# A change to a kernel

A Trainium2 kernel in raw Bass. Each change is traced through the code before it is run; then its result is given, and at the end why.

## The inputs

From the reference program:

~~~python
kernel_name = 'mk_conv_attn_hybrid_d4_conv_nhwc128_r2_65a61b'
~~~

The reference program's inputs, by name, type and shape:

~~~text
x: float32 [2, 32, 32, 64]
L0_conv_w_in: float32 [256, 64]
L0_conv_conv_w: float32 [128, 1, 3, 3]
L0_conv_conv_b: float32 [128]
L0_conv_x_proj_w: float32 [4, 40, 128]
L0_conv_dt_w: float32 [4, 128, 8]
L0_conv_dt_b: float32 [4, 128]
L0_conv_A_logs: float32 [512, 16]
L0_conv_Ds: float32 [512]
L0_conv_ln_w: float32 [128]
L0_conv_ln_b: float32 [128]
L0_conv_w_out: float32 [64, 128]
L1_conv_Wf: float32 [64, 64]
L1_conv_bf: float32 [64]
L1_conv_Wi: float32 [64, 64]
L1_conv_bi: float32 [64]
L1_conv_Wd: float32 [64, 64]
L1_conv_bd: float32 [64]
L1_conv_A_real: float32 [32, 7, 7]
L1_conv_A_imag: float32 [32, 7, 7]
L1_conv_B_real: float32 [32, 7, 7]
L1_conv_B_imag: float32 [32, 7, 7]
L2_attn_w_in: float32 [384, 64]
L2_attn_w_out: float32 [64, 128]
L2_attn_b_out: float32 [64]
L2_attn_ln_w: float32 [64]
L2_ffn_router_w: float32 [64, 8]
L2_ffn_router_b: float32 [8]
L2_ffn_expert_w: float32 [8, 64, 64]
L2_ffn_expert_b: float32 [8, 64]
L3_attn_v_matrix: float32 [4, 8, 1, 64, 64]
L3_attn_q_matrix: float32 [4, 8, 1, 64, 64]
L3_ffn_sigma: float32 [16]
L3_ffn_phi: float32 [2048, 16]
L3_ffn_M_u: float32 [4, 3, 64, 64]
L3_ffn_M_phi_plus: float32 [4, 16, 64, 64]
L3_ffn_M_phi_minus: float32 [4, 16, 64, 64]
L3_ffn_log_weights: float32 [4]
L3_ffn_gumbel: float32 [4]
~~~

## The kernel

This version passes the check below. Parts that the changes do not touch are left out, as marked.

~~~python
from contextlib import ExitStack
import numpy as np
import concourse.bass as bass
from concourse import mybir
F32 = mybir.dt.float32
F32R = mybir.dt.float32r
ALU = mybir.AluOpType
ACT = mybir.ActivationFunctionType
AX = mybir.AxisListType
ADD, SUB, MUL, MAX, MIN = ALU.add, ALU.subtract, ALU.mult, ALU.max, ALU.min
P = 128
B, H, W, C = 2, 32, 32, 64
L = H * W
HALF = L // 2
DI, NS, RANK = 128, 16, 8
DIRS = (1, 2, 3, 0)
ND = len(DIRS)
GROUPS = DI // (P // NS)
UNITS = ND * B * GROUPS
PER = B * GROUPS
C2 = C // 2
KK = 49
T2 = 16
HEADS, DH = 4, 32
QKV = 3 * HEADS * DH
TILES = 8
UN = TILES * B
E = 8
LAYERS, LH = 4, 8
KF = 16
TAPS = 3
TOE = 2 * HALF + 1
SPANS = ((0, 64), (64, 128), (128, 256), (256, 512))
LOG_RATE_MAX, STEP_MIN = 69.0, 1e-28
_o = 0
CONST = {}
for _name, _n in (("ident", P), ("pair", P), ("red", 4 * 32), ("mean", P), ("center", P),
                  ("heads", P), ("split", P), ("merge", 4 * P), ("rank", E), ("sign", 1)):
    CONST[_name] = (_o, _o + _n)
    _o += _n
NCONST = _o
V_CONVB, V_D, V_LNW, V_LNB, V_BF, V_BI, V_BD, NVEC = 0, 1, 5, 6, 7, 9, 11, 13
R_BOUT, R_LNW, R_RB, R_LW, R_GU, NROW = 0, 64, 128, 136, 140, 144
STEPS = {
    "scalar": ("pick_exp", "k_exp", "k_tok_ready", "r_exp", "g_t_ready",
              "w_out_ready", "filters_out"),
    "vector": ("pick_logits", "picked", "x2_ready", "k_max", "ctx_ready",
              "mix_ready", "attn_done", "r_shifted", "gates_ready", "moe_done", "zeroed", "lin_done"),
    "tensor": ("l1_done", "k_done", "k_turned", "ctx_done", "mix_done",
              "attn_out", "router_done", "g_turned", "bias_done", "w_turned", "lin_out",
              "ar_done"),
}
def wait(engine, sem, value):
    if isinstance(value, int) and value <= 0:
        return
    engine.wait_ge(sem, value)
def program(nc, x_cm, consts, vec, rows, sel_c, w_in, conv_w, w_dt, w_bc, par, w_out, w_gate, ab, dft,
            w_qv, w_k, w_attn, w_router, w_expert, b_expert, v_t, q_t, phi, sigma, m_phi, m_u, out):
    with ExitStack() as ctx:
        def sb(name, shape, dtype=F32):
            return ctx.enter_context(nc.sbuf_tensor(name, shape, dtype))
        sems = {}
        def sig(name):
            if name not in sems:
                sems[name] = ctx.enter_context(nc.semaphore(name))
            return sems[name]
        steps_made = {engine: 0 for engine in STEPS}
        def step_of(name):
            return next((engine, names.index(name) + 1) for engine, names in STEPS.items() if name in names)
        def reach(name):
            engine, value = step_of(name)
            steps_made[engine] += 1
            assert steps_made[engine] == value, name
            return sig(engine + "_steps")
        def after(name):
            engine, value = step_of(name)
            return sig(engine + "_steps"), value
        ps = ctx.enter_context(nc.psum_tensor("ps", [P, 8, HALF], F32))
        def banks(a, n=2):
            return ps[:, a:a + n, :].rearrange("p a n -> p (a n)")
        cst = sb("cst", [P, NCONST])
# ... lines 82 to 87 left out
        def con(name):
            return cst[:, CONST[name][0]:CONST[name][1]]
        ident = con("ident")
# ... lines 91 to 95 left out
        AREA = 36 * L + KF
        area = sb("area", [P, AREA])
        cut = [0]
        def take(n):
            a = cut[0]
            cut[0] += n
            assert cut[0] <= AREA, cut
            return area[:, a:a + n]
# ... lines 104 to 128 left out
        xn1, sp_f, sp_i, sp_r, sp_a, sp_x, sp_d, sp_o, sp_v, sp_m, sp_n, sp_s = (take(L) for _ in range(12))
# ... lines 130 to 136 left out
        ln_c, ln_q, xn, xn_t = take(L), take(L), take(L), take(L)
# ... lines 138 to 148 left out
        b_exp_sb = take(UN * C)
# ... lines 150 to 153 left out
        gates = take(6 * P)
# ... lines 155 to 160 left out
        w_ar = take(4 * TAPS * P).rearrange("p (g a m) -> p g a m", g=4, a=TAPS)
        y_back = ln_q
# ... lines 163 to 179 left out
        phi_dram = nc.dram_tensor("phi_scaled", [2 * KF, 640], F32)
        def chainer(engine, sem):
            count = [0]
            def link(ins, hold=True):
                count[0] += 1
                ins.then_inc(sem, 1)
                if hold:
                    engine.wait_ge(sem, count[0])
            return link
        HEAD = 8
        def scan_loop(engine, slot):
            for s in range(HEAD):
                slot(0, s)
            with engine.Fori(0, ND - 1) as k:
                for s in range(HEAD, PER):
                    slot(k, s)
                for s in range(HEAD):
                    slot(k + 1, s)
            for s in range(HEAD, PER):
                slot(ND - 1, s)
        def split_slot(k, s):
            b, i = divmod(s, GROUPS)
            return B * k + b, b, i
        def following(k, b):
            return (k, 1) if b == 0 else (k + 1, 0)
        def ends(k, b):
            return isinstance(k, int) and k == ND - 1 and b == B - 1
        def image_half(u):
            b, h = divmod(u, 2)
            return b, h, slice(h * HALF, (h + 1) * HALF)
        def in_image_order(b, d, h):
            if d == 1:
                return xs[:, b, 1, ::-1][:, h * HALF:(h + 1) * HALF]
            grid = xs[:, b, d, :].rearrange("p (w h) -> p h w", w=W)
            if d == 2:
                grid = grid[:, ::-1, ::-1]
            return grid[:, 16 * h:16 * h + 16, :]
        centered_bank = (6, 7, 2, 3)
        var_bank = (0, 1, 4, 5)
        POOL_COLS = 160
        def recurrence(engine, link, cols):
            def pairs(t):
                return t.rearrange("p (r n) -> p r n", r=2)[:, :, cols]
            width = cols.stop - cols.start
            f, i, r, x, d, o, v, m, n = (pairs(t) for t in (sp_f, sp_i, sp_r, sp_x, sp_d, sp_o, sp_v, sp_m, sp_n))
            s, lg = pairs(sp_s), pairs(sp_a)
            def both(t):
                return t.unsqueeze(1).broadcast_to([P, 2, width])
            def tt(out, a, b, op, hold=True):
                link(engine.tensor_tensor(out, a, b, op), hold)
            engine.wait_ge(sig("x_out"), 1)
# ... lines 231 to 238 left out
                ins.then_inc(sig("relu_out"), 1)
            engine.wait_ge(sig("relu_out"), 1)
            engine.wait_ge(sig("gates_out"), 2)
            tt(v, r, lg, ADD)
            engine.wait_ge(sig("gates_out"), 4)
            tt(v, v, i, MUL, False)
            tt(d, both(spec[:, 0, cols]), f, MUL, False)
            tt(o, ai2[:, :, cols], f, MUL)
            tt(v, v, m, MUL)
            for level in range(4):
                tt(m, d, v, MUL, False)
                tt(n, o, v[:, ::-1, :], MUL)
                tt(m, m, n, ADD)
                tt(v, v, m, ADD, level == 3)
                if level < 3:
                    tt(s[:, 0, :], d[:, 0, :], d[:, 1, :], ADD, False)
                    tt(s[:, 1, :], o[:, 0, :], o[:, 1, :], MUL, False)
                    tt(n, d, d, MUL)
                    tt(o, o, both(s[:, 0, :]), MUL, False)
                    tt(d, n, both(s[:, 1, :]), ADD)
        def units(t):
            return t.rearrange("p (u c) -> p u c", u=UN)
        def over(t, n):
            return t.unsqueeze(2).broadcast_to([P, t.shape[1], n])
        tok_flat = tok[:].rearrange("p j n -> p (j n)")
        st_sum, st_var, st_rstd, st_dif = (small[:, a:a + UN] for a in (64, 80, 96, 112))
        bn = small[:, 256:352].rearrange("p (u s) -> p u s", u=UN)
        def norm_dve(dve, link, n, src, dst):
            for u in range(UN):
                ins = dve.bn_stats(bn[:, u, :], units(src)[:, u, :])
            link(ins)
            dve.tensor_tensor(st_sum, bn[:, :, 1], bn[:, :, 4], ADD)
            link(dve.tensor_tensor(st_dif, bn[:, :, 1], bn[:, :, 4], SUB), False)
            link(dve.tensor_tensor(st_var, bn[:, :, 2], bn[:, :, 5], ADD))
            link(dve.tensor_tensor(st_dif, st_dif, st_dif, MUL))
            dve.scalar_tensor_tensor(st_var, st_dif, C / 4, st_var, MUL, ADD).then_inc(sig("norm_var"), 1)
            link(dve.scalar_tensor_tensor(units(ln_c), over(st_sum, C), -0.5, units(src), MUL, ADD))
            dve.wait_ge(sig("norm_rstd"), n)
            dve.tensor_tensor(units(dst), units(ln_c), over(st_rstd, C), MUL).then_inc(sig("normed"), 1)
        def norm_act(act, link, n):
            act.wait_ge(sig("norm_var"), n)
            link(act.activation(st_rstd, st_var, ACT.Ln, bias=eps5[:], scale=1.0 / C))
            act.activation(st_rstd, st_rstd, ACT.Exp, scale=-0.5).then_inc(sig("norm_rstd"), 1)
        def filtered(engine, k, a, s):
            wait(engine, sig("convolved"), 2 * k + s + 1)
            if s == 0 and (not isinstance(k, int) or k >= 2):
                engine.wait_ge(sig("mixed"), k - 1)
            b = 0 if engine is nc.scalar else 1
            dst, src = filt[64 * s:64 * s + 64, a, b, :], banks(2 + 2 * s)[64 * b:64 * b + 64]
            if b == 0:
                engine.activation(dst, src, ACT.Copy).then_inc(sig("filtered_0"), 1)
            else:
                engine.tensor_copy(dst, src).then_inc(sig("filtered_1"), 1)
        def filter_loop(engine, split_rows):
            def pair_of(k0, more):
                for a in range(2):
                    for s in range(2):
                        filtered(engine, k0 + a, a, s)
                    if more:
                        split_rows(k0 + 2 + a, a)
            pair_of(0, True)
            with engine.Fori(1, KF // 2 - 1) as pair:
                pair_of(2 * pair, True)
            pair_of(KF - 2, False)
        def copy_g(engine, l, copy, src):
            b = 0 if engine is nc.vector else 1
            engine.wait_ge(sig("g_done"), l + 1)
            own = slice(64 * b, 64 * b + 64)
            extra = () if b == 0 else (ACT.Copy,)
            for row in range(2):
                at = slice(64 * row, 64 * row + 64)
                copy(g_two[at, b, at], src[own, own], *extra)
            copy(g_sb[own, own], src[own, own], *extra).then_inc(sig(f"g_ready_{b}"), 1)
        block = ctx.enter_context(nc.Block())
        @block.sync
        def _(sp):
            def load(name, dst, src):
                sp.dma_start(dst, src).then_inc(sig(name), 16)
            load("x_in", x_res[:], x_cm)
            load("w_in_in", w_in_sb, w_in)
            load("pair_in", cst[:, 0:2 * P], consts[:, 0:2 * P])
            load("conv_w_in", convw_b, conv_w.broadcast_to([P, 9 * DI]))
            load("vecs_in", vecs[:], vec)
            load("par_in", par_sb[:], par)
            load("w_dt_in", w_dt_sb, w_dt)
            load("w_bc_in", w_all[:, :, 1:3, :], w_bc)
            load("ab_in", ab_sb, ab)
            load("dft_in", dft_sb[0:2 * KK, :, :], dft)
            load("sel_in", sel_in, sel_c)
            load("consts_in", cst[:, 2 * P:], consts[:, 2 * P:])
            load("rows_in", rowb[:], rows.broadcast_to([P, NROW]))
            load("filters_in", phi_sb, phi)
            load("filters_in", sig_sb[:, 0:1], sigma)
            load("out_gate_in", w_out_sb[:], w_out)
            load("out_gate_in", w_gate_sb[:], w_gate)
            sp.wait_ge(sig("phi_scaled"), 1)
            sp.dma_start(phi_dram.ap(), phi_sb).then_inc(sig("phi_out"), 16)
            def restack(n, b):
                for what, (ready, parts) in enumerate((("delta_split", (ta, te)), ("u_split", (tu, tw)))):
                    wait(sp, sig(ready), n + 1)
                    if what == 0:
                        wait(sp, sig("steps_spread"), GROUPS * (n - 1))
                    for part, src in enumerate(parts):
                        for half in range(2):
                            sp.dma_start(stack[64 * part:64 * part + 64, b, what, half, :].bitcast(F32),
                                         src[64 * half:64 * half + 64]).then_inc(sig("stacked"), 16)
            for n in range(B * ND):
                restack(n, n % B)
            sp.wait_ge(sig("l0_half"), 2)
            for i in range(4):
                load("m_in", m_in[i], m_phi[:, i])
            load("linear_weights_in", v_sb, v_t)
            load("linear_weights_in", q_sb, q_t)
            sp.wait_ge(sig("dve_recurred"), 1)
            sp.wait_ge(sig("pool_recurred"), 1)
            load("token_weights_in", w_qv_sb, w_qv)
            load("token_weights_in", w_k_sb, w_k)
            load("token_weights_in", w_attn_sb, w_attn)
            load("token_weights_in", w_rt_sb, w_router)
            load("token_weights_in", w_exp_sb, w_expert)
            load("token_weights_in", b_exp_sb, b_expert)
            sp.wait_ge(sig("m_added"), 4)
            load("ar_in", ar_in, m_u)
            sp.wait_ge(*after("attn_done"))
            sp.wait_ge(sig("phi_out"), 16)
            for odd, cols in ((0, HALF), (1, HALF + 1)):
                src = bass.AP(phi_dram, 640 * odd + 1 - odd, [[1, P], [2 * 640, KF], [1, cols]])
                sp.dma_start(toep[:, :, odd * HALF:odd * HALF + cols], src).then_inc(sig("toep_in"), 16)
            for h in range(2):
                sp.wait_ge(sig("out_ready"), h + 1)
                sp.dma_start(out[:, h * HALF:(h + 1) * HALF], fin[:, h * HALF:(h + 1) * HALF]).then_inc(sig("stored"), 16)
            sp.wait_ge(sig("stored"), 32)
# ... lines 371 to 388 left out
            def rest(n):
                wait(pool, sig("w_rest"), n + 1)
                pool.tensor_tensor(te, te, tw, ADD).then_inc(sig("rest_ready"), 1)
            def low(n):
                wait(pool, sig("delta_high"), n + 1)
                pool.tensor_tensor(high(te), tz, ta, SUB).then_inc(sig("delta_split"), 1)
# ... lines 395 to 416 left out
            def of_span(g):
                return w_seg.rearrange("p k (g e) -> p k g e", g=4)[:, :, g, :]
# ... lines 419 to 443 left out
            def weights(k, a):
                if not isinstance(k, int) or k >= 2:
                    pool.wait_ge(sig("mixed"), k - 1)
                pool.tensor_copy(w_work[:, a:a + 1, :], w_seg[:, bass.ds(k, 1), :]).then_inc(sig("w_work_set"), 1)
# ... lines 448 to 454 left out
        def _(act):
# ... lines 456 to 475 left out
            def set_weights(k):
                act.activation(w_now.unsqueeze(1), w_all[:, bass.ds(k, 1), :, :],
                               ACT.Copy).then_inc(sig("w_now_set"), 1)
                act.activation(bias_now[:].unsqueeze(1), par_sb[:, bass.ds(k, 1), 16:17],
                               ACT.Copy).then_inc(sig("bias_set"), 1)
            def set_rates(k):
                wait(act, sig("decayed"), PER * k)
                act.activation(par_now[:].unsqueeze(1), par_sb[:, bass.ds(k, 1), 0:16],
                               ACT.Copy).then_inc(sig("rates_set"), 1)
# ... lines 485 to 545 left out
            def conv_out(b):
                act.wait_ge(sig("conv_done"), b + 1)
                act.activation(xs[:, b, 3, :], banks(0), ACT.Silu,
                               bias=vecs[:, V_CONVB:V_CONVB + 1]).then_inc(sig("xc_ready"), 1)
            def gate_out(b):
                act.wait_ge(sig("z_done"), b + 1)
                act.activation(z_gate[:, b, :], banks(6), ACT.Silu).then_inc(sig("z_ready"), 1)
# ... lines 553 to 582 left out
            def square(u):
                b, h, cols = image_half(u)
                act.wait_ge(sig("y_centered"), u + 1)
                act.activation(squares[b][:, cols], ps[:, centered_bank[u], :], ACT.Square).then_inc(sig("y_squares"), 1)
            def root(u):
                b, h, cols = image_half(u)
                act.wait_ge(sig("y_var"), u + 1)
                link(act.activation(squares[b][:, cols], ps[:, var_bank[u], :], ACT.Ln, bias=eps5[:]))
                act.activation(squares[b][:, cols], squares[b][:, cols], ACT.Exp, scale=-0.5).then_inc(sig("y_rstd"), 1)
            def affine(u):
                b, h, cols = image_half(u)
                act.wait_ge(sig("y_normed"), u + 1)
                act.activation(ysum[b][:, cols], ysum[b][:, cols], ACT.Identity, bias=vecs[:, V_LNB:V_LNB + 1],
                               scale=vecs[:, V_LNW:V_LNW + 1]).then_inc(sig("y_affine"), 1)
# ... lines 597 to 601 left out
            act.activation(small[:, 5:6], small[:, 4:5], ACT.Exp, scale=-0.5).then_inc(sig("gn_rstd"), 1)
            def pairs(t):
                return t.rearrange("p (r n) -> p r n", r=2)
            act.wait_ge(sig("gates_done"), 2)
# ... lines 606 to 614 left out
                act.wait_ge(sig("gates_done"), 3 + g)
                for r in range(2):
                    bias = small[:, 26 + r:27 + r] if col is None else vecs[:, col + r:col + r + 1]
                    ins = act.activation(pairs(dst)[:, r, :], ps[:, 2 * g + r, :], ACT.Sigmoid, bias=bias)
                ins.then_inc(sig("gates_out"), 1)
            act.preload_act_table_set("natural_log_exp_and_others")
            act.wait_ge(sig("m_in"), 64)
            act.wait_ge(*after("picked"))
            for i in range(4):
                for s in range(2):
                    at = 56 + 4 * s + i
                    act.activation(m_in[i][:, s], m_in[i][:, s], ACT.Copy,
                                   scale=small[:, at:at + 1]).then_inc(sig("m_weighted"), 1)
            def to_tokens(n, dst, first=2):
                act.wait_ge(sig("turned"), n)
                act.activation(dst, banks(first), ACT.Copy).then_inc(sig("turned_out"), 1)
            to_tokens(1, tok_flat)
            norm_act(act, link, 1)
            to_tokens(2, xn_t, 0)
# ... lines 634 to 636 left out
            def v_and_q(h):
                act.wait_ge(sig("qv_done"), h + 1)
                act.activation(v_tok[:, h * L:(h + 1) * L], banks(2), ACT.Copy).then_inc(sig("v_out"), 1)
                act.wait_ge(sig("q_shifted"), h + 1)
                act.activation(q_e[:, h * L:(h + 1) * L], q_e[:, h * L:(h + 1) * L], ACT.Exp).then_inc(sig("q_exp"), 1)
            v_and_q(0)
            act.wait_ge(*after("k_turned"))
            act.activation(k_tok, ps[:, 4:8, :].rearrange("p a n -> p (a n)"), ACT.Copy).then_inc(reach("k_tok_ready"), 1)
            v_and_q(1)
            for h in range(2):
                act.wait_ge(sig("q_turned"), h + 1)
                act.activation(q_t_sb[:, h * L:(h + 1) * L], banks(2 * h), ACT.Copy).then_inc(sig("q_t_ready"), 1)
            norm_act(act, link, 2)
            norm_act(act, link, 3)
            to_tokens(3, xn_t, 0)
            act.wait_ge(*after("r_shifted"))
            act.activation(gates[:, 0:P], gates[:, 0:P], ACT.Exp).then_inc(reach("r_exp"), 1)
            act.wait_ge(*after("g_turned"))
            act.activation(gates[:, 5 * P:6 * P], ps[:, 3, 0:P], ACT.Copy).then_inc(reach("g_t_ready"), 1)
            norm_act(act, link, 4)
            to_tokens(4, xn_t, 0)
            act.wait_ge(*after("zeroed"))
            copy_g(act, 0, act.activation, ps[:, 2, 0:P])
            for l in range(LAYERS):
                act.wait_ge(sig("t_done"), l + 1)
                act.activation(t_sb, ps[:, 3, :], ACT.Copy).then_inc(sig("t_out"), 1)
                act.wait_ge(sig("wt_done"), l + 1)
                act.activation(wt_sb, ps[:, 6, 0:P], ACT.Copy).then_inc(sig("wt_out"), 1)
                if l == 0:
                    act.wait_ge(sig("ar_in"), 16)
# ... lines 667 to 669 left out
                if l < LAYERS - 1:
                    copy_g(act, l + 1, act.activation, ps[:, 7, 0:P])
            act.wait_ge(*after("w_turned"))
            act.activation(wt_sb, ps[:, 6, 0:P], ACT.Copy).then_inc(reach("w_out_ready"), 1)
            def toep_high(k, a):
                if not isinstance(k, int) or k >= 2:
                    act.wait_ge(sig("convolved"), 2 * k - 2)
                act.activation(toep_hl[:, a, 0:1, :], toep[:, bass.ds(k, 1), :], ACT.Copy).then_inc(sig("toep_high"), 1)
            act.wait_ge(sig("toep_in"), 32)
            for a in range(2):
                toep_high(a, a)
            norm_act(act, link, 5)
            act.wait_ge(sig("normed"), 5)
            act.activation(xn_hl[:, 0, :], xn, ACT.Copy).then_inc(sig("xn_high"), 1)
            act.wait_ge(sig("turned"), 5)
            for t in range(2):
                act.activation(u_t[:, t, 1:HALF + 1].rearrange("p (q n) -> p q n", q=4),
                               banks(0).rearrange("p (q t n) -> p t q n", q=4, t=2)[:, t, :, ::-1],
                               ACT.Copy).then_inc(sig("u_t_ready"), 1)
            filter_loop(act, toep_high)
            act.wait_ge(sig("mixed"), KF)
            act.wait_ge(*after("ar_done"))
            act.activation(y_back.rearrange("p (t g n) -> p (t g) n", t=4, g=2)[:, :, ::-1],
                           banks(0).rearrange("p (g n) -> p g n", n=P), ACT.Copy).then_inc(reach("filters_out"), 1)
        @block.vector
        def _(dve):
            link = chainer(dve, sig("dve_step"))
            pair_ps = ps[:, 7, 0:2]
            def group_norm(x, n):
                for h in range(2):
                    link(dve.bn_stats(small[:, 8 + 6 * h:14 + 6 * h], x[:, h * HALF:(h + 1) * HALF]))
                dve.bn_aggr(small[:, 0:2], small[:, 8:20]).then_inc(sig("gn_stats"), 1)
                dve.wait_ge(sig("gn_pair"), n)
                link(dve.tensor_copy(small[:, 20:22], pair_ps))
                link(dve.tensor_tensor(small[:, 2:3], small[:, 0:1], small[:, 20:21], SUB))
                dve.scalar_tensor_tensor(small[:, 3:4], small[:, 2:3], small[:, 2:3], small[:, 21:22],
                                         MUL, ADD).then_inc(sig("gn_var"), 1)
                dve.wait_ge(sig("gn_rstd"), n)
# ... lines 708 to 744 left out
            def finish_soft(n, k, b, step):
                if step == 0:
                    wait(dve, sig("tz_ready"), n + 1)
                    wait(dve, sig("log_ready"), n + 1)
                    dve.scalar_tensor_tensor(tz, tz, STEP_MIN, ta, MAX, ADD).then_inc(sig("soft_sum"), 1)
                elif step == 1:
                    wait(dve, sig("soft_sum"), n + 1)
                    wait(dve, sig("rest_ready"), n + 1)
                    dve.tensor_tensor(tz, tz, te, ADD).then_inc(sig("delta_ready"), 1)
                elif step == 2:
                    wait(dve, sig("delta_ready"), n + 1)
                    dve.tensor_tensor(tw.unsqueeze(1), tz.unsqueeze(1),
                                      xs[:, b, bass.ds(k, 1), :], MUL).then_inc(sig("u_ready"), 1)
                elif step == 3:
                    wait(dve, sig("u_high"), n + 1)
                    dve.tensor_tensor(high(tw), tw, tu, SUB).then_inc(sig("u_split"), 1)
            def drive_unit(n, b, i):
                if i == 0:
                    wait(dve, sig("b_ready"), n + 1)
                wait(dve, sig("drives_spread"), GROUPS * n + i + 1)
                wait(dve, sig("scanned"), GROUPS * n + i - 3)
                dve.tensor_tensor(drive[:, i % 4, :], banks(2), b_rep[:, b, :], MUL).then_inc(sig("driven"), 1)
            def slot(k, s):
                n, b, i = split_slot(k, s)
# ... lines 769 to 771 left out
                elif not ends(k, b):
                    drive_unit(n + 1, nb, 0)
                wait(dve, sig("decayed"), GROUPS * n + i + 1)
                wait(dve, sig("driven"), GROUPS * n + i + 1)
                wait(dve, sig("summed"), 4 * n + i // 4 - 1)
                dve.tensor_tensor_scan(state[:, i % 8, :], decay[:, i % 2, :], drive[:, i % 4, :], 0.0,
                                       MUL, ADD).then_inc(sig("scanned"), 1)
                if i in (6, 7, 8, 10) and not ends(k, b):
                    finish_soft(n + 1, nk, nb, {6: 0, 7: 1, 8: 2, 10: 3}[i])
                if isinstance(k, int) and k == ND - 1 and s == GROUPS + 5:
                    dve.wait_ge(sig("summed"), 4 * (B * ND - 1))
                    dve.scalar_tensor_tensor(ysum[0], xs[:, 0, 3, :], small[:, 24:25], banks(4),
                                             MUL, ADD).then_inc(sig("y_last"), 1)
            def scan_orders(b):
                dve.wait_ge(sig("xc_ready"), b + 1)
                nat = xs[:, b, 3, :]
                turned_grid = nat.rearrange("p (h w) -> p w h", h=H)
                dve.tensor_copy(xs[:, b, 0, :].rearrange("p (w h) -> p w h", w=W), turned_grid)
                dve.tensor_copy(xs[:, b, 1, :], nat[:, ::-1])
                dve.tensor_copy(xs[:, b, 2, :].rearrange("p (w h) -> p w h", w=W),
                                turned_grid[:, ::-1, ::-1]).then_inc(sig("orders_ready"), 1)
# ... lines 793 to 810 left out
            for i in (GROUPS - 2, GROUPS - 1):
                dve.wait_ge(sig("scanned"), UNITS)
                dve.tensor_tensor(state[:, i % 8, :], state[:, i % 8, :], c_rep[:, 1, :],
                                  MUL).then_inc(sig("weighed_last"), 1)
            dve.wait_ge(sig("y_free"), B * (ND - 1) + 1)
            dve.wait_ge(sig("summed"), 4 * B * ND)
            for h in range(2):
                _, _, cols = image_half(2 + h)
# ... lines 819 to 825 left out
            def normalise(u):
                b, h, cols = image_half(u)
                dve.wait_ge(sig("y_rstd"), u + 1)
                dve.tensor_tensor(ysum[b][:, cols], ps[:, centered_bank[u], :], (te, tw)[b][:, cols],
                                  MUL).then_inc(sig("y_normed"), 1)
            def gate(u):
                b, h, cols = image_half(u)
                dve.wait_ge(sig("y_affine"), u + 1)
                dve.tensor_tensor(ysum[b][:, cols], ysum[b][:, cols], z_gate[:, b, cols], MUL).then_inc(sig("y_gated"), 1)
# ... lines 835 to 857 left out
            def q_half(h):
                st = small[:, 136 + 32 * h:168 + 32 * h]
                rep = st.rearrange("p (u h) -> p u h", u=8).unsqueeze(3).broadcast_to([P, 8, HEADS, DH])
                return st, rep, q_e[:, h * L:(h + 1) * L].rearrange("p (u h d) -> p u h d", u=8, h=HEADS)
# ... lines 862 to 879 left out
            def row(col, n=C):
                return rowb[:, col:col + n].unsqueeze(1).broadcast_to([P, UN, n])
            dve.wait_ge(*after("attn_out"))
            link(dve.tensor_tensor(units(xn), units(banks(6)), row(R_BOUT), ADD))
            norm_dve(dve, link, 2, xn, xn_t)
# ... lines 885 to 891 left out
            ranks = rank.unsqueeze(1).broadcast_to([P, UN, E])
            dve.wait_ge(*after("router_done"))
            link(dve.tensor_tensor(lg, ps[:, 2, 0:P].rearrange("p (u e) -> p u e", u=UN), row(R_RB, E), ADD))
            link(dve.tensor_reduce(top, lg, AX.X, MAX))
            dve.tensor_tensor(lg, lg, over(top, E), SUB).then_inc(reach("r_shifted"), 1)
            dve.wait_ge(*after("r_exp"))
            def first_best(dst, src, best):
                link(dve.tensor_reduce(best, src, AX.X, MAX))
                link(dve.tensor_tensor(dst, src, over(best, E), ALU.is_equal))
                link(dve.tensor_tensor(dst, dst, ranks, MUL))
                link(dve.tensor_reduce(den, dst, AX.X, MAX))
                link(dve.tensor_tensor(dst, dst, over(den, E), ALU.is_equal))
# ... lines 904 to 918 left out
                dve.tensor_tensor(prods[u % 4].rearrange("p (e c) -> p e c", e=E),
                                  ps[:, 4 + u % 4, :].rearrange("p (e c) -> p e c", e=E),
                                  g2[:, u, :].unsqueeze(2).broadcast_to([P, E, C]), MUL).then_inc(sig("weighted"), 1)
                if u % 2 == 1:
                    dve.wait_ge(sig("weighted"), u)
                    dve.tensor_reduce(units(xn)[:, u - 1, :], prods[(u - 1) % 4].rearrange("p (e c) -> p c e", e=E),
                                      AX.X, ADD).then_inc(sig("even_sum"), 1)
            dve.wait_ge(sig("even_sum"), UN // 2)
            dve.wait_ge(sig("odd_sum"), UN // 2)
            link(dve.tensor_tensor(tok_flat, tok_flat, xn, ADD))
            dve.wait_ge(*after("bias_done"))
            link(dve.tensor_tensor(tok_flat, tok_flat, banks(0), ADD))
            dve.sem_inc(reach("moe_done"), 1)
            norm_dve(dve, link, 4, tok_flat, xn)
            dve.memset(is_sb, 0.0)
            dve.memset(g_sb, 0.0)
            dve.memset(g_two, 0.0).then_inc(reach("zeroed"), 1)
            dve.wait_ge(*after("zeroed"))
            copy_g(dve, 0, dve.tensor_copy, ps[:, 2, 0:P])
            for l in range(LAYERS):
                dve.wait_ge(sig("s_done"), l + 1)
# ... lines 940 to 942 left out
                    ins = dve.scalar_tensor_tensor(is_sb[r, r], ps[r, 4, r], 1.0 / (L * LH), con("ident")[r, r],
                                                   MUL, ADD)
# ... lines 945 to 949 left out
            def toep_low(k, a):
                dve.wait_ge(sig("toep_high"), k + 1)
                dve.tensor_tensor(toep_hl[:, a, 1:2, :], toep[:, bass.ds(k, 1), :],
                                  toep_hl[:, a, 0:1, :].bitcast(F32), SUB).then_inc(sig("toep_low"), 1)
            for a in range(2):
                toep_low(a, a)
            dve.wait_ge(*after("lin_out"))
            link(dve.tensor_tensor(tok_flat, tok_flat, banks(0), ADD))
            dve.sem_inc(reach("lin_done"), 1)
            norm_dve(dve, link, 5, tok_flat, xn)
            dve.wait_ge(sig("xn_high"), 1)
            dve.tensor_tensor(xn_hl[:, 1, :], xn, xn_hl[:, 0, :].bitcast(F32), SUB).then_inc(sig("xn_low"), 1)
            filter_loop(dve, toep_low)
            for h in range(2):
                dve.wait_ge(sig("out_turned"), h + 1)
                dve.tensor_tensor(fin[:, h * HALF:(h + 1) * HALF], tok_flat[:, h * HALF:(h + 1) * HALF],
                                  ps[:, 2 + h, :], ADD).then_inc(sig("out_ready"), 1)
        @block.tensor
        def _(pe):
            def half(ap, h):
                return ap[:, h * HALF:(h + 1) * HALF]
            def keep_busy(n):
                for _ in range(n):
                    pe.matmul(ps[:, 7, :], ident, cst[:, 0:HALF], start=True, stop=True)
            def pair_mean(n):
                pe.wait_ge(sig("gn_stats"), n)
                pe.matmul(ps[:, 7, 0:2], con("pair"), small[:, 0:2], start=True, stop=True).then_inc(sig("gn_pair"), 1)
            pe.wait_ge(sig("pair_in"), 16)
            pair_mean(1)
# ... lines 979 to 983 left out
            def convolution(b, h):
                for t in range(9):
                    dy, dx = divmod(t, 3)
                    for part in range(2):
                        mm = pe.matmul(ps[:, h, :], front_hl[:, part, t * DI:(t + 1) * DI],
                                       pads[b][:, 16 * h + dy:16 * h + dy + 16, dx:dx + W],
                                       start=(t + part == 0), stop=(t + part == 9))
                if h == 1:
                    mm.then_inc(sig("conv_done"), 1)
            def gate(b):
                for h in range(2):
                    for part in range(2):
                        mm = pe.matmul(ps[:, 6 + h, :], front_hl[:, part, 10 * DI:11 * DI],
                                       pads[b][:, 16 * h + 1:16 * h + 17, 1:1 + W], start=(part == 0), stop=(part == 1))
                mm.then_inc(sig("z_done"), 1)
            def project(n, k, b, what, h):
                if h == 0:
                    if what == 0:
                        wait(pe, sig("w_now_set"), k + 1)
                        wait(pe, sig("c_ready"), n)
                    else:
                        wait(pe, sig(("abs_ready", "b_ready")[what - 1]), n + 1)
                mm = pe.matmul(ps[:, 6 + h, :].unsqueeze(1), w_now[:, what, :],
                               xs[:, b, bass.ds(k, 1), h * HALF:(h + 1) * HALF], start=True, stop=True)
                if h == 1:
                    mm.then_inc(sig("projected"), 1)
            def spread(n, b, i):
                u = GROUPS * n + i
                if i == 0:
                    wait(pe, sig("stacked"), 128 * (n + 1))
                j, v = i % 4, i // 4
                for what, used, spread_out in ((1, "driven", "drives_spread"), (0, "decayed", "steps_spread")):
                    wait(pe, sig(used), u)
                    for h in range(2):
                        mm = pe.matmul(ps[:, 2 * what + h, :], sel[:, 4 * (j % 2) + v, :],
                                       stack[:, b, what, j // 2, h * HALF:(h + 1) * HALF],
                                       start=True, stop=True)
                    mm.then_inc(sig(spread_out), 1)
# ... lines 1022 to 1035 left out
            def center_first(step):
                term, h = divmod(step, 2)
                if step == 0:
                    pe.wait_ge(sig("c_ready"), B * ND)
                    pe.wait_ge(sig("y_free"), B * (ND - 1))
                if step == 6:
                    pe.wait_ge(sig("y_last"), 1)
                src = in_image_order(0, term, h) if term < 3 else half(ysum[0], h)
                mm = pe.matmul(ps[:, centered_bank[h], :], con("center"), src, start=(term == 0), stop=(term == 3))
                if term == 3:
                    mm.then_inc(sig("y_centered"), 1)
# ... lines 1047 to 1050 left out
                def free():
                    if ends(k, b):
                        pe.wait_ge(sig("y_last"), 1)
                    else:
                        wait(pe, sig("y_free"), n + 1)
# ... lines 1056 to 1098 left out
            def center(u):
                b, h, cols = image_half(u)
                pe.wait_ge(sig("y_ready"), h + 1)
                pe.matmul(ps[:, centered_bank[u], :], con("center"), ysum[b][:, cols],
                          start=True, stop=True).then_inc(sig("y_centered"), 1)
            def variance(u):
                b, h, cols = image_half(u)
                pe.wait_ge(sig("y_squares"), u + 1)
                pe.matmul(ps[:, var_bank[u], :], con("mean"), (te, tw)[b][:, cols],
                          start=True, stop=True).then_inc(sig("y_var"), 1)
            def project_out(u):
                b, h, cols = image_half(u)
                pe.wait_ge(sig("y_gated"), u + 1)
                mm = pe.matmul(ps[64 * b:64 * b + 64, h, :], w_out_sb[:], ysum[b][:, cols], start=True, stop=True)
                if b == 1:
                    mm.then_inc(sig("l0_half"), 1)
# ... lines 1115 to 1133 left out
            def turn(src, bank):
                for j in range(TILES):
                    mm = pe.transpose(ps[:, bank + j // 4, (j % 4) * P:(j % 4 + 1) * P], src(j), ident)
                mm.then_inc(sig("turned"), 1)
            def tile(t):
                return lambda j: t[:, j * P:(j + 1) * P]
# ... lines 1140 to 1150 left out
            def queries_and_values(h):
                for j in range(4 * h, 4 * h + 4):
                    for what in range(2):
                        mm = pe.matmul(ps[:, 2 * what + j % 4 // 2, j % 2 * 256:(j % 2 + 1) * 256], tile(xn_t)(j),
                                       w_qv_sb[:, what * 256:(what + 1) * 256], start=True, stop=True)
                mm.then_inc(sig("qv_done"), 1)
# ... lines 1157 to 1176 left out
            pe.wait_ge(*after("ctx_ready"))
            pe.matmul(ps[:, 5, 0:C], ctx_m, w_attn_sb, start=True, stop=True).then_inc(reach("mix_done"), 1)
            pe.wait_ge(*after("mix_ready"))
            for h in range(2):
                pe.wait_ge(sig("q_t_ready"), h + 1)
                for u in range(8):
                    mm = pe.matmul(ps[:, 6 + h, u * C:(u + 1) * C], tile(q_t_sb)(8 * h + u), mix_m,
                                   start=True, stop=True)
            mm.then_inc(reach("attn_out"), 1)
            pe.wait_ge(sig("normed"), 3)
            turn(tile(xn), 0)
            pe.wait_ge(sig("turned_out"), 3)
            for j in range(TILES):
                mm = pe.matmul(ps[:, 2, j * 16:(j + 1) * 16], tile(xn_t)(j), w_rt_sb, start=True, stop=True)
            mm.then_inc(reach("router_done"), 1)
            for u in range(UN):
                if u == 4:
                    pe.wait_ge(*after("gates_ready"))
                    pe.transpose(ps[:, 3, 0:P], gates[:, P:2 * P], ident).then_inc(reach("g_turned"), 1)
                if u >= 4:
                    pe.wait_ge(sig("weighted"), u - 3)
                pe.matmul(ps[:, 4 + u % 4, :], tile(xn_t)(u // B), w_exp_sb[:, (u % B) * 512:(u % B + 1) * 512],
                          start=True, stop=True).then_inc(sig("expert_done"), 1)
            pe.wait_ge(*after("g_t_ready"))
            for h in range(2):
                mm = pe.matmul(ps[:, h, :], gates[:, 5 * P:6 * P], half(b_exp_sb, h), start=True, stop=True)
            mm.then_inc(reach("bias_done"), 1)
            pe.wait_ge(sig("normed"), 4)
            for j in range(TILES):
                mm = pe.matmul(ps[:, 2, 0:P], tile(xn)(j), tile(xn)(j), start=(j == 0), stop=(j == TILES - 1))
            mm.then_inc(sig("g_done"), 1)
            turn(tile(xn), 0)
            pe.wait_ge(sig("linear_weights_in"), 32)
            for l in range(LAYERS):
                for b in range(B):
# ... lines 1212 to 1222 left out
                if l < LAYERS - 1:
                    pe.matmul(ps[:, 5, 0:P], g_sb, is_sb, start=True, stop=True).then_inc(sig("gs_done"), 1)
                wait(pe, sig("wt_out"), l)
                pe.matmul(ps[:, 6, 0:P], is_sb, wt_sb if l else ident, start=True, stop=True).then_inc(sig("wt_done"), 1)
                if l < LAYERS - 1:
                    pe.wait_ge(sig("gs_out"), l + 1)
                    pe.matmul(ps[:, 7, 0:P], is_sb, u_sb, start=True, stop=True).then_inc(sig("g_done"), 1)
            pe.wait_ge(sig("wt_out"), LAYERS)
            pe.transpose(ps[:, 6, 0:P], wt_sb, ident).then_inc(reach("w_turned"), 1)
            pe.wait_ge(*after("w_out_ready"))
            pe.wait_ge(sig("turned_out"), 4)
            for j in range(TILES):
                mm = pe.matmul(ps[:, j // 4, (j % 4) * P:(j % 4 + 1) * P], tile(xn_t)(j), wt_sb, start=True, stop=True)
            mm.then_inc(reach("lin_out"), 1)
            pe.wait_ge(sig("normed"), 5)
            turn(tile(xn), 0)
            pe.wait_ge(sig("xn_low"), 1)
            def convolve(k, a, s):
                if s == 0:
                    pe.wait_ge(sig("toep_low"), k + 1)
                if not isinstance(k, int) or k >= 1:
                    for b in range(B):
                        pe.wait_ge(sig(f"filtered_{b}"), 2 * k + s - 1)
                for t in range(2):
                    for q in range(4):
                        n, first, j = HALF - P * q, (0 if s == 0 else HALF + t), 2 * q + (t ^ s)
                        for i, (x_part, row_part) in enumerate(((0, 0), (0, 1), (1, 0))):
                            mm = pe.matmul(ps[:, 2 + 2 * s + t, P * q:HALF], xn_hl[:, x_part, j * P:(j + 1) * P],
                                           toep_hl[:, a, row_part, first:first + n],
                                           start=(q + i == 0), stop=(q == 3 and i == 2))
                mm.then_inc(sig("convolved"), 1)
            def mix(k, a, first=False):
                pe.wait_ge(sig("w_work_set"), k + 1)
                for b in range(B):
                    pe.wait_ge(sig(f"filtered_{b}"), 2 * k + 2)
                for g in (3, 2, 1, 0):
                    lo, hi = SPANS[g]
                    for b in range(B):
                        mm = pe.matmul(
                            ps[64 * b:64 * b + 64, lo // 256, :].rearrange(
                                "p (t n) -> p t n", t=2)[:, :, lo % 256:lo % 256 + hi - lo],
                            w_work[:, a, g * C:(g + 1) * C],
                            filt[:, a, b, :].rearrange("p (t n) -> p t n", t=2)[:, :, lo:hi],
                            start=first and g >= 2, stop=False, skip_group_check=True)
                mm.then_inc(sig("mixed"), 1)
            convolve(0, 0, 0)
            convolve(0, 0, 1)
            convolve(1, 1, 0)
            pe.wait_ge(sig("u_t_ready"), 2)
            mix(0, 0, True)
            convolve(1, 1, 1)
            with pe.Fori(1, KF // 2) as pair:
                convolve(2 * pair, 0, 0)
                mix(2 * pair - 1, 1)
                convolve(2 * pair, 0, 1)
                convolve(2 * pair + 1, 1, 0)
                mix(2 * pair, 0)
                convolve(2 * pair + 1, 1, 1)
            mix(KF - 1, 1)
            pe.wait_ge(sig("ar_added"), 4)
            pe.wait_ge(sig("u_t_zero"), 1)
            for g in (3, 2, 1, 0):
                lo, hi = SPANS[g]
                bank, at = lo // 256, lo % 256
                out_v = ps[:, bank, :].rearrange("p (t n) -> p t n", t=2)[:, :, at:at + hi - lo]
                for a, dst, src in ((0, out_v, u_t[:, :, 1 + lo:1 + hi]), (2, out_v, u_t[:, :, lo:hi]),
                                    (1, out_v[:, 0, :], u_t[:, 1, lo:hi]), (1, out_v[:, 1, :], u_t[:, 0, 1 + lo:1 + hi])):
                    mm = pe.matmul(dst, w_ar[:, g, a, :], src, start=False, stop=(g % 2 == 0 and a == 1),
                                   skip_group_check=True)
            mm.then_inc(reach("ar_done"), 1)
            pe.wait_ge(*after("filters_out"))
            flat = y_back.rearrange("p (h t q n) -> p h t q n", h=2, t=2, q=2)
            for q in range(4):
                for t in range(2):
                    j = 2 * q + t
                    mm = pe.transpose(ps[:, 2 + j // 4, (j % 4) * P:(j % 4 + 1) * P], flat[:, q // 2, t, q % 2, :], ident)
                if q % 2 == 1:
                    mm.then_inc(sig("out_turned"), 1)
def constants():
    c = np.zeros((P, NCONST), np.float32)
    def part(name):
        return c[:, CONST[name][0]:CONST[name][1]]
# ... lines 1305 to 1326 left out
def layouts(i):
    two = lambda a: np.concatenate([a, a], 0)
    d = list(DIRS)
    def blocks(a):
        out = np.zeros((B, C) + a.shape[1:-1] + (B, a.shape[-1]), np.float32)
        for b in range(B):
            out[b, ..., b, :] = a
        return out.reshape((P,) + a.shape[1:-1] + (B * a.shape[-1],))
    def heads(a):
        return a.reshape(LAYERS, 4, 2, C, C).transpose(2, 4, 0, 1, 3).reshape(P, LAYERS, 4, C)
# ... lines 1337 to 1343 left out
    for col, name in ((V_BF, "bf"), (V_BI, "bi"), (V_BD, "bd")):
        vec[:, col:col + 2] = np.tile(i["L1_conv_" + name].reshape(2, C2).T, (4, 1))
# ... lines 1346 to 1386 left out
_OUT = ((P, TILES * P), "float32")
def kernel(**inputs):
    import concourse.bacc as _bacc
    from concourse.bass_utils import run_bass_kernel_spmd as _run
    arrays = {f"in_{k}_dram": np.ascontiguousarray(v) for k, v in
              layouts({k: np.asarray(v) for k, v in inputs.items()}).items()}
    nc = _bacc.Bacc("TRN2", target_bir_lowering=False, num_devices=1)
    args = [nc.dram_tensor(k, a.shape, mybir.dt.from_np(a.dtype), kind="ExternalInput").ap()
            for k, a in arrays.items()]
    out = nc.dram_tensor("out_0_dram", _OUT[0], F32, kind="ExternalOutput").ap()
    program(nc, *args, out)
    got = _run(nc, [arrays], core_ids=[0]).results[0]["out_0_dram"]
    return got[::-1].reshape(P, 4, 2, B, C).transpose(3, 1, 0, 2, 4).reshape(B, H, W, C)
~~~

## The check

Each version is built for the chip and then run in the instruction-level simulator with its race detector on. The run must end, and the outputs must be finite and agree with the reference within bounds. A version can fail by a data race, a semaphore race, a deadlock, NaN or inf, wrong values, a read of memory that it has not written, or a refusal by the build. The simulator fills memory that was never written with NaN and refuses most reads of bytes that still belong to an earlier tile. The race detector takes semaphore waits and drains, with what follows from them, as order. Queue order serves between TensorE's matmuls and transposes, except in the row-tile case below; on another engine it does not order a compute instruction's write after an earlier compute instruction's read, whatever the distance. It also counts as data races, when nothing orders them, two engines on one PSUM bank and 32-partition quadrant, reads included; two matmuls from different row tiles of one tiling mode into one bank and quadrant; and two Pool instructions in which different Q7 cores both read or both write the same 16 partitions, the cores being counted from each operand's start partition. A wait on an engine's compute instruction covers its earlier compute instructions. Most reads of SBUF or PSUM bytes last written under another tensor's name are refused, padding included.

## Change 1, to the kernel above

~~~diff
--- before.py
+++ after.py
@@ -43,12 +43,11 @@
 R_BOUT, R_LNW, R_RB, R_LW, R_GU, NROW = 0, 64, 128, 136, 140, 144
 STEPS = {
     "scalar": ("pick_exp", "k_exp", "k_tok_ready", "r_exp", "g_t_ready",
-              "w_out_ready", "filters_out"),
+              "w_out_ready"),
     "vector": ("pick_logits", "picked", "x2_ready", "k_max", "ctx_ready",
               "mix_ready", "attn_done", "r_shifted", "gates_ready", "moe_done", "zeroed", "lin_done"),
     "tensor": ("l1_done", "k_done", "k_turned", "ctx_done", "mix_done",
-              "attn_out", "router_done", "g_turned", "bias_done", "w_turned", "lin_out",
-              "ar_done"),
+              "attn_out", "router_done", "g_turned", "bias_done", "w_turned", "lin_out"),
 }
 def wait(engine, sem, value):
     if isinstance(value, int) and value <= 0:
@@ -245,6 +244,9 @@
             tt(d, both(spec[:, 0, cols]), f, MUL, False)
             tt(o, ai2[:, :, cols], f, MUL)
             tt(v, v, m, MUL)
+            mine = "diagonal_0" if engine is nc.vector else "diagonal_1"
+            engine.sem_inc(sig(mine), 1)
+            squared = pairs(xn1)
             for level in range(4):
                 tt(m, d, v, MUL, False)
                 tt(n, o, v[:, ::-1, :], MUL)
@@ -252,10 +254,12 @@
                 tt(v, v, m, ADD, level == 3)
                 if level < 3:
                     tt(s[:, 0, :], d[:, 0, :], d[:, 1, :], ADD, False)
-                    tt(s[:, 1, :], o[:, 0, :], o[:, 1, :], MUL, False)
-                    tt(n, d, d, MUL)
+                    tt(s[:, 1, :], o[:, 0, :], o[:, 1, :], MUL)
                     tt(o, o, both(s[:, 0, :]), MUL, False)
-                    tt(d, n, both(s[:, 1, :]), ADD)
+                    engine.wait_ge(sig("squared"), level + 1)
+                    tt(d, squared, both(s[:, 1, :]), ADD)
+                    if level < 2:
+                        engine.sem_inc(sig(mine), 1)
         def units(t):
             return t.rearrange("p (u c) -> p u c", u=UN)
         def over(t, n):
@@ -309,6 +313,15 @@
                 at = slice(64 * row, 64 * row + 64)
                 copy(g_two[at, b, at], src[own, own], *extra)
             copy(g_sb[own, own], src[own, own], *extra).then_inc(sig(f"g_ready_{b}"), 1)
+        def back(engine):
+            engine.wait_ge(sig("mixed"), KF)
+            h = 0 if engine is nc.scalar else 1
+            dst = y_back[:, h * HALF:(h + 1) * HALF].rearrange("p (g n) -> p g n", n=P)[:, :, ::-1]
+            src = ps[:, h, :].rearrange("p (g n) -> p g n", n=P)
+            if h == 0:
+                engine.activation(dst, src, ACT.Copy).then_inc(sig("back_0"), 1)
+            else:
+                engine.tensor_copy(dst, src).then_inc(sig("back_1"), 1)
         block = ctx.enter_context(nc.Block())
         @block.sync
         def _(sp):
@@ -621,6 +634,10 @@
             act.wait_ge(sig("m_in"), 64)
             act.wait_ge(*after("picked"))
             for i in range(4):
+                if i < 3:
+                    act.wait_ge(sig("diagonal_0"), i + 1)
+                    act.wait_ge(sig("diagonal_1"), i + 1)
+                    act.activation(xn1, sp_d, ACT.Square).then_inc(sig("squared"), 1)
                 for s in range(2):
                     at = 56 + 4 * s + i
                     act.activation(m_in[i][:, s], m_in[i][:, s], ACT.Copy,
@@ -687,10 +704,7 @@
                                banks(0).rearrange("p (q t n) -> p t q n", q=4, t=2)[:, t, :, ::-1],
                                ACT.Copy).then_inc(sig("u_t_ready"), 1)
             filter_loop(act, toep_high)
-            act.wait_ge(sig("mixed"), KF)
-            act.wait_ge(*after("ar_done"))
-            act.activation(y_back.rearrange("p (t g n) -> p (t g) n", t=4, g=2)[:, :, ::-1],
-                           banks(0).rearrange("p (g n) -> p g n", n=P), ACT.Copy).then_inc(reach("filters_out"), 1)
+            back(act)
         @block.vector
         def _(dve):
             link = chainer(dve, sig("dve_step"))
@@ -778,7 +792,7 @@
                                        MUL, ADD).then_inc(sig("scanned"), 1)
                 if i in (6, 7, 8, 10) and not ends(k, b):
                     finish_soft(n + 1, nk, nb, {6: 0, 7: 1, 8: 2, 10: 3}[i])
-                if isinstance(k, int) and k == ND - 1 and s == GROUPS + 5:
+                if isinstance(k, int) and k == ND - 1 and s == GROUPS + 4:
                     dve.wait_ge(sig("summed"), 4 * (B * ND - 1))
                     dve.scalar_tensor_tensor(ysum[0], xs[:, 0, 3, :], small[:, 24:25], banks(4),
                                              MUL, ADD).then_inc(sig("y_last"), 1)
@@ -925,9 +939,8 @@
                                       AX.X, ADD).then_inc(sig("even_sum"), 1)
             dve.wait_ge(sig("even_sum"), UN // 2)
             dve.wait_ge(sig("odd_sum"), UN // 2)
-            link(dve.tensor_tensor(tok_flat, tok_flat, xn, ADD))
             dve.wait_ge(*after("bias_done"))
-            link(dve.tensor_tensor(tok_flat, tok_flat, banks(0), ADD))
+            link(dve.tensor_tensor(tok_flat, banks(0), xn, ADD))
             dve.sem_inc(reach("moe_done"), 1)
             norm_dve(dve, link, 4, tok_flat, xn)
             dve.memset(is_sb, 0.0)
@@ -960,6 +973,7 @@
             dve.wait_ge(sig("xn_high"), 1)
             dve.tensor_tensor(xn_hl[:, 1, :], xn, xn_hl[:, 0, :].bitcast(F32), SUB).then_inc(sig("xn_low"), 1)
             filter_loop(dve, toep_low)
+            back(dve)
             for h in range(2):
                 dve.wait_ge(sig("out_turned"), h + 1)
                 dve.tensor_tensor(fin[:, h * HALF:(h + 1) * HALF], tok_flat[:, h * HALF:(h + 1) * HALF],
@@ -1199,7 +1213,8 @@
                           start=True, stop=True).then_inc(sig("expert_done"), 1)
             pe.wait_ge(*after("g_t_ready"))
             for h in range(2):
-                mm = pe.matmul(ps[:, h, :], gates[:, 5 * P:6 * P], half(b_exp_sb, h), start=True, stop=True)
+                pe.matmul(ps[:, h, :], gates[:, 5 * P:6 * P], half(b_exp_sb, h), start=True, stop=False)
+                mm = pe.matmul(ps[:, h, :], ident, half(tok_flat, h), start=False, stop=True)
             mm.then_inc(reach("bias_done"), 1)
             pe.wait_ge(sig("normed"), 4)
             for j in range(TILES):
@@ -1251,7 +1266,7 @@
                                            toep_hl[:, a, row_part, first:first + n],
                                            start=(q + i == 0), stop=(q == 3 and i == 2))
                 mm.then_inc(sig("convolved"), 1)
-            def mix(k, a, first=False):
+            def mix(k, a, first=False, last=False):
                 pe.wait_ge(sig("w_work_set"), k + 1)
                 for b in range(B):
                     pe.wait_ge(sig(f"filtered_{b}"), 2 * k + 2)
@@ -1263,7 +1278,7 @@
                                 "p (t n) -> p t n", t=2)[:, :, lo % 256:lo % 256 + hi - lo],
                             w_work[:, a, g * C:(g + 1) * C],
                             filt[:, a, b, :].rearrange("p (t n) -> p t n", t=2)[:, :, lo:hi],
-                            start=first and g >= 2, stop=False, skip_group_check=True)
+                            start=first and g >= 2, stop=last and g in (0, 3), skip_group_check=True)
                 mm.then_inc(sig("mixed"), 1)
             convolve(0, 0, 0)
             convolve(0, 0, 1)
@@ -1278,7 +1293,6 @@
                 convolve(2 * pair + 1, 1, 0)
                 mix(2 * pair, 0)
                 convolve(2 * pair + 1, 1, 1)
-            mix(KF - 1, 1)
             pe.wait_ge(sig("ar_added"), 4)
             pe.wait_ge(sig("u_t_zero"), 1)
             for g in (3, 2, 1, 0):
@@ -1287,10 +1301,11 @@
                 out_v = ps[:, bank, :].rearrange("p (t n) -> p t n", t=2)[:, :, at:at + hi - lo]
                 for a, dst, src in ((0, out_v, u_t[:, :, 1 + lo:1 + hi]), (2, out_v, u_t[:, :, lo:hi]),
                                     (1, out_v[:, 0, :], u_t[:, 1, lo:hi]), (1, out_v[:, 1, :], u_t[:, 0, 1 + lo:1 + hi])):
-                    mm = pe.matmul(dst, w_ar[:, g, a, :], src, start=False, stop=(g % 2 == 0 and a == 1),
-                                   skip_group_check=True)
-            mm.then_inc(reach("ar_done"), 1)
-            pe.wait_ge(*after("filters_out"))
+                    pe.matmul(dst, w_ar[:, g, a, :], src, start=False, stop=False,
+                              skip_group_check=True)
+            mix(KF - 1, 1, last=True)
+            for h in range(2):
+                pe.wait_ge(sig(f"back_{h}"), 1)
             flat = y_back.rearrange("p (h t q n) -> p h t q n", h=2, t=2, q=2)
             for q in range(4):
                 for t in range(2):
~~~

### Trace

1. Hunks in order.
 - STEPS loses `filters_out` (scalar) and `ar_done` (tensor).
 - `recurrence`: `diagonal_0`/`diagonal_1` increments; `n = d*d` is dropped; `tt(s[:, 1, :]...)` now holds; `d` is rebuilt from `pairs(xn1)` after `squared`.
 - New `back`: banks 0 and 1 to `y_back`, split over ACT and DVE.
 - ACT `m_in` loop: three Squares from `sp_d` into `xn1`.
 - ACT tail uses `back(act)`. The `y_last` slot moves from GROUPS+5 to GROUPS+4.
 - The MoE residual moves into the bias matmul (banks 0, 1); DVE does one add.
 - DVE calls `back(dve)`. `mix` gains `last`; `mix(KF - 1, 1)` moves after the AR matmuls. PE waits `back_0` and `back_1`.

2. Step counters. `reach` asserts positions. `w_out_ready` stays scalar 6 and `lin_out` stays tensor 11; both removed names were last in their tuples, and their `reach` and `after` calls are deleted. The numbering holds.

3. Recurrence, first trip. Is `d` complete when `diagonal` rises? `tt(d, ..., False)` is followed by held `tt(o...)` and `tt(v, v, m, MUL)`, whose wait is on the full link count. `sem_inc` stands after that wait, so `d` has landed. ACT waits for both diagonals at 1, so both column ranges of `sp_d` are written before Square reads the whole L. Both ranges together fill each half.

4. Level 0 on either engine: `m = d*v` unheld, `n` held, `m+n` held, `v+=m` unheld, `s0` unheld, `s1` held. That last wait covers the own reads of `d` and the write of `s0`. Next `o *= s0` is unheld, then `wait_ge(squared, 1)`, then `d = squared + s1` held. ACT's read of `d` ended before `squared` reached 1, so the write-after-read on `d` is closed across engines. `o` is complete at the hold on `d`, before the next level's `n = o*v`.

5. Counts: the initial increment gives 1, after level 0 it is 2, after level 1 it is 3, and `level < 2` stops there. ACT waits for 1, 2, 3 at i = 0, 1, 2; engines wait `squared` 1, 2, 3 at levels 0, 1, 2. i = 3 has no wait. Does ACT overwrite `xn1` while it is being read? Level 0's read of `squared` is held before the second increment, and ACT needs both increments. Closed. Each semaphore has one incrementing engine, so no value can be met by a different increment.

6. Could `xn1` still have an older reader? PE's gate matmuls are its natural readers. ACT has passed `gates_done` 3+g before this loop, and both recurring engines have passed `gates_out` 4 before the diagonal. `xn1` has its own `take(L)` range. Other names laid over it, and any later read, stand in left-out lines. The printed token-weight loads wait for `dve_recurred` and `pool_recurred`, so after the last read of the squares.

7. Can the new cycle deadlock? ACT needs `m_in` 64 and `picked` before the first Square. `m_in` loads follow `l0_half`, before the sync queue waits on `dve_recurred`, so that side is free. `picked` is a DVE step, and where it falls beside DVE's recurrence is left out; so is where Pool waits `m_weighted`. If either stood wrongly there would be a cycle, but no printed line shows one: `pick_exp` must precede ACT's wait on `picked`, and `m_added` is awaited by sync only after both recurrences. This stays open as residual risk.

8. `y_last` at b = 1, i = 4, n = 7. The wait is `summed` 28. The scan at i = 4 has already waited `4*7 + 1 - 1` = 28, so the earlier position adds no dependency. Banks 4 and 5 hold image 0's finished sum, and PE's `free` for the final n waits on `y_last`. No other printed access to banks 4 and 5 falls between. The body of `sum_states` is not shown.

9. Bias matmul. For each h, `gates[:, 5P:6P]` gives 128 output rows and 512 columns with `start=True`; then `ident` times `half(tok_flat, h)` covers the same area with `start=False`. The bits are set by the first, so the second adds; the Trainium skill's PSUM page states this rule. Both operands are plain fp32 SBUF by printed types, except `tok`, whose allocation is left out but which DVE uses with no bitcast. The output is one bank each. Banks 0 and 1 were copied out by `to_tokens(3)`, and PE waited `turned_out` 3.

10. Who wrote `tok_flat` before this PE read? The attention residual in left-out lines, ahead of norm 3; PE waited `normed` 3 and later `g_t_ready`, which descends from `gates_ready` on DVE. The dropped first add used to modify `tok_flat` before bias; it is gone, so PE sees the unmodified residual. DVE overwrites it only after `bias_done`. Result: bias + tok + xn, the same sum. `xn` is complete through `even_sum` 8 and `odd_sum` 8. The add has one PSUM and one SBUF input, which is legal.

11. Moved mix. The loop's pairs 1 to 7 issue mix 1 to 14. AR then adds into banks 0 and 1 with `start=False`. The bits were cleared and set by `mix(0, 0, True)`: g=3 opens bank 1, g=2 opens bank 0 for each 64-partition half, and g=1, 0 fill disjoint columns. Neither AR nor mix 15 has `start`, so both add and order only changes rounding. Stops fall on g=3 (bank 1) and g=0 (last in bank 0). The stop flag has no observable effect per the Trainium skill's PSUM page.

12. Does PE now block? Before mix 15 it needs `ar_added` 4 and `u_t_zero` 1. Their producers are left out; Pool's printed `weights` at k = 15 waits only `mixed` 14, reached by mix 13. `filtered` at k = 15 waits `mixed` 14 too, and all convolutions have been issued. No printed wait for 16 precedes those increments; `back` is the last thing on ACT, and on DVE is followed only by `out_turned`.

13. `mixed` 16 is on mix 15's last matmul. AR and mix both use all 128 rows, and the skill's tensor engine page says matmuls complete in program order, so 16 covers AR, replacing `ar_done`. ACT reads bank 0 and DVE bank 1: separate banks. Destination: the old eight groups of 128, reversed in n, become four and four at the same offsets. PE waits `back_0` and `back_1`, covering both halves. Banks 2 and 3 were last read by `filtered`, and mix 15 waited for 32 of each.

14. DVE, in place of ACT, now writes `y_back` over `ln_q`'s upper half. Its former users belong to earlier phases, and DVE's wait on `mixed` 16 follows all of them that feed PE. PE's reads of `w_ar`, `filt` and `u_t` are finished at 16. Nothing printed races.

15. Weighing. No printed line shows a fault. The riskiest new access is ACT's Square over `xn1` and `sp_d` shared with two engines; `engine.wait_ge(sig("squared"), level + 1)` together with the paired diagonal waits closes it. The residual risk is the unseen place of `picked` and the `m_weighted` waits, a deadlock if misplaced. The forecast is a pass.

Verdict before the run: it passes the check (chance of passing: 84 in 100).

### Result

The version passed the check.

## Why change 1 passed

A near version deadlocked:

~~~text
DeadlockException: Deadlock detected!
simulate(): machine quiescent with 23 timeline(s) still parked — deadlock:
  The program has branches, so an instruction said to be still to come may never run.
  Core 0: ACT is stuck at I-1374 (EventSemaphor
~~~

From that version to this one (the hunks that bear on the fault; 4 others are left out):

~~~diff
--- before.py
+++ after.py
@@ -315,4 +314,13 @@
                 copy(g_two[at, b, at], src[own, own], *extra)
             copy(g_sb[own, own], src[own, own], *extra).then_inc(sig(f"g_ready_{b}"), 1)
+        def back(engine):
+            engine.wait_ge(sig("mixed"), KF)
+            h = 0 if engine is nc.scalar else 1
+            dst = y_back[:, h * HALF:(h + 1) * HALF].rearrange("p (g n) -> p g n", n=P)[:, :, ::-1]
+            src = ps[:, h, :].rearrange("p (g n) -> p g n", n=P)
+            if h == 0:
+                engine.activation(dst, src, ACT.Copy).then_inc(sig("back_0"), 1)
+            else:
+                engine.tensor_copy(dst, src).then_inc(sig("back_1"), 1)
         block = ctx.enter_context(nc.Block())
         @block.sync
@@ -697,8 +705,5 @@
                                ACT.Copy).then_inc(sig("u_t_ready"), 1)
             filter_loop(act, toep_high)
-            act.wait_ge(sig("mixed"), KF)
-            act.wait_ge(*after("ar_done"))
-            act.activation(y_back.rearrange("p (t g n) -> p (t g) n", t=4, g=2)[:, :, ::-1],
-                           banks(0).rearrange("p (g n) -> p g n", n=P), ACT.Copy).then_inc(reach("filters_out"), 1)
+            back(act)
         @block.vector
         def _(dve):
@@ -1296,8 +1302,9 @@
                 for a, dst, src in ((0, out_v, u_t[:, :, 1 + lo:1 + hi]), (2, out_v, u_t[:, :, lo:hi]),
                                     (1, out_v[:, 0, :], u_t[:, 1, lo:hi]), (1, out_v[:, 1, :], u_t[:, 0, 1 + lo:1 + hi])):
-                    mm = pe.matmul(dst, w_ar[:, g, a, :], src, start=False, stop=(g % 2 == 0 and a == 1),
-                                   skip_group_check=True)
-            mm.then_inc(reach("ar_done"), 1)
-            pe.wait_ge(*after("filters_out"))
+                    pe.matmul(dst, w_ar[:, g, a, :], src, start=False, stop=False,
+                              skip_group_check=True)
+            mix(KF - 1, 1, last=True)
+            for h in range(2):
+                pe.wait_ge(sig(f"back_{h}"), 1)
             flat = y_back.rearrange("p (h t q n) -> p h t q n", h=2, t=2, q=2)
             for q in range(4):
~~~

The place most easily broken is the last increment of `mixed`. ACT and DVE both stand in `back` at `engine.wait_ge(sig("mixed"), KF)`, which is 16. By the code's count, `mix(0, 0, True)` gives 1 and the seven trips of `pe.Fori(1, KF // 2)` give 14, so 15 in all. Only `mix(KF - 1, 1, last=True)` supplies the sixteenth.

The near version has no such call. The diff from it adds this line and removes no other `mix(KF - 1, 1)`, so its `mixed` stops at 15. ACT then waits for ever at `act.wait_ge(sig("mixed"), KF)`, likely the `EventSemaphor` instruction I-1374 of the message. `filters_out` never rises, so PE parks, and DVE parks at `out_turned`.

The moved call also makes dropping `ar_done` sound. The autoregressive matmuls now precede it on PE. The Trainium skill's TensorE page says that matmuls complete in program order, so `mixed` at 16 covers them too. Each matmul there has `start=False` and adds onto bits set by mix 0. `back` then reads bank 0 on ACT and bank 1 on DVE, which are separate banks, and PE waits for both `back_0` and `back_1`.

The trace in hindsight. The forecast was right. Steps 11 to 13 decided it: they count mixes 1 to 14 in the loop, put the sixteenth increment on mix 15 and let it stand for `ar_done`. Step 15 ranks the Square over `xn1` as riskiest, whereas the near version broke at the count of `mixed`, which step 13 had already closed. Steps 6, 7, 10, 12 and 14 rested partly on left-out lines: other uses of `xn1` and `ln_q`, the place of `picked` and `m_weighted`, the attention residual, and the producers of `ar_added` and `u_t_zero`. The pass settles the deadlock doubt of step 7 for the simulator, and the checker found no race on `xn1` or `ln_q`. A chip run is not run.

To carry over. When the last call of a counted series is moved past other work on PE, count every increment of its semaphore against the final wait. Then check that the work whose own signal was dropped comes before the last increment on PE.
